# A change to a kernel

A Trainium2 kernel in raw Bass. Each change is traced through the code before it is run; then its result is given, and at the end why.

## The inputs

From the reference program:

~~~python
kernel_name = 'mk_perceiver_d1_seqx_r8_2c7224'
~~~

The reference program's inputs, by name, type and shape:

~~~text
x: float32 [64, 64, 128]
ctx_1024: float32 [64, 128, 128]
mask_Bx1x1xS2_ik0: int32 [64, 1, 1, 128]
L0_xattn_Wq: float32 [128, 128]
L0_xattn_bq: float32 [128]
L0_xattn_Wk: float32 [128, 128]
L0_xattn_bk: float32 [128]
L0_xattn_Wv: float32 [128, 128]
L0_xattn_bv: float32 [128]
L0_xattn_Wo: float32 [128, 128]
L0_xattn_bo: float32 [128]
L0_attn_Wq: float32 [128, 512]
L0_attn_Wk: float32 [128, 512]
L0_attn_Wv: float32 [128, 128]
L0_attn_Wg: float32 [128, 128]
L0_attn_Wgk1: float32 [128, 16]
L0_attn_Wgk2: float32 [16, 512]
L0_attn_bgk2: float32 [512]
L0_attn_Wo: float32 [128, 128]
L0_attn_gnw: float32 [32]
L0_ffn_router_w: float32 [128, 8]
L0_ffn_router_b: float32 [8]
L0_ffn_w1: float32 [8, 128, 1024]
L0_ffn_w2: float32 [8, 512, 128]
~~~

## The kernel

This version passes the check below. Parts that the changes do not touch are left out, as marked.

~~~python
from contextlib import ExitStack
import concourse.bass as bass
from concourse import mybir
F32 = mybir.dt.float32
BF16 = mybir.dt.bfloat16
I32 = mybir.dt.int32
ALU = mybir.AluOpType
ACT = mybir.ActivationFunctionType
AX = mybir.AxisListType
P = 128
B, SQ, D = 64, 64, 128
SK = 128
H, DH = 16, 8
EPS = 1e-5
SCALE = DH ** -0.5
MASKED = -1000000000.0
NT = B * SQ // P
NU = 4
ROW = 2 * D + 2
VW = 32
def cross_attention(nc, rows, xres, ident, wts, slots, later, x, ctx_in, mask, Wq, bq, Wk, bk, Wv, bv, Wo, bo, ident_in, heads_in):
    x_t = x.rearrange("(n b) s d -> n (b s) d", b=2)
    ctx_t = ctx_in.rearrange("(n b) k d -> n k b d", b=2)
    mask_t = mask.rearrange("(n b) a c k -> n (a c) (b k)", b=2)
    with ExitStack() as ctx:
        def sb(name, shape, dt=F32):
            return ctx.enter_context(nc.sbuf_tensor(name, shape, dt))
        def psum(name):
            return ctx.enter_context(nc.psum_tensor(name, [P, 512], F32))
        def sem(name):
            return ctx.enter_context(nc.semaphore(name))
# ... lines 32 to 55 left out
        S = [psum("S0"), psum("S1")]
        PT = [psum("PT0"), psum("PT1")]
        TB = psum("TB")
        KO = psum("KO")
        VY = psum("VY")
        OB = psum("OB")
# ... lines 62 to 64 left out
        s = {n: sem(n) for n in (
            "stats_ready", "aggr_ready", "veps_ready", "rstd_ready", "xn_ready", "turned", "turned_out",
            "kv_ready", "kv_out", "q_ready", "q_out", "k_out", "q_spread", "mask_ready", "residual_ready", "logits_ready", "max_ready",
            "dif_ready", "prob_ready", "pt_ready", "pt_out", "pv_ready", "osum_ready", "o_turned", "rc_ready", "on_ready", "ot_ready",
            "ot_out", "y_ready", "x1_ready")}
        NCONST = 11
        block = ctx.enter_context(nc.Block())
        def run(eng, step, tail):
            for i in range(3):
                step(i, i % 2)
            with eng.Fori(3, NT - 3, 2) as i:
                step(i, 1)
                step(i + 1, 0)
            for i in range(NT - 3, NT):
                step(i, i % 2)
            tail(NT)
        def from_(i, k):
            return not isinstance(i, int) or i >= k
        def has(i, k):
            return not isinstance(i, int) or i + k < NT
        def half(i, p):
            return i // 2 if isinstance(i, int) else (i - p) // 2
# ... lines 87 to 91 left out
            def load(i, p):
                sp.dma_start(xres[:, bass.ds(i, 1), :], x_t[bass.ds(i, 1)].rearrange("n p d -> p n d")).then_inc(tile_in[p], 16)
                sp.dma_start(cin[:, p], ctx_t[bass.ds(i, 1)].rearrange("n k b d -> k (n b) d")).then_inc(tile_in[p], 16)
                if True:
                    sp.dma_start(mki[0:1, p, :], mask_t[bass.ds(i, 1)].rearrange("n a c -> (n a) c")).then_inc(tile_in[p], 16)
# ... lines 97 to 105 left out
        def _(pool):
# ... lines 107 to 111 left out
            nc.gpsimd.memset(pad[:, :], 0.0).then_inc(ones_set, 1)
            pool.wait_ge(ones_set, 5)
            nc.gpsimd.memset(pad[:, 2 * D:2 * D + 1].bitcast(I32), 1 << 20).then_inc(ones_set, 1)
            pool.wait_ge(ones_set, 6)
            pool.dma_start(slots.rearrange("(n p) w -> p n w", p=P),
                           pad[:, :].rearrange("p (a w) -> p a w", a=1).broadcast_to([P, slots.shape[0] // P, ROW])).then_inc(wts["cleared"], 16)
            pool.wait_ge(const_in, 16 * NCONST)
            def power(i, p):
                pool.wait_ge(s["veps_ready"], i + 1)
                nc.gpsimd.tensor_tensor(rstd[:, p:p + 1], veps[:, p:p + 1], halfs[:, :], ALU.pow).then_inc(s["rstd_ready"], 1)
            def prepare(i, p):
                pool.wait_ge(tile_in[p], 48 * (half(i, p) + 1))
                if from_(i, 2):
                    pool.wait_ge(s["logits_ready"], NU * (i - 1))
                pool.wait_ge(s["stats_ready"], i + 1)
                pool.wait_ge(s["xn_ready"], i + 1)
                nc.gpsimd.tensor_tensor(xres[:, bass.ds(i, 1), :], xres[:, bass.ds(i, 1), :],
                                        bor[:, :].rearrange("p (n d) -> p n d", n=1), ALU.add).then_inc(s["residual_ready"], 1)
                nc.gpsimd.tensor_scalar(mkb[:, p, :], mki[:, p, :], MASKED, None, ALU.mult).then_inc(s["mask_ready"], 1)
            def spread(i, p):
                pool.wait_ge(s["q_out"], i + 1)
                if from_(i, 2):
                    pool.wait_ge(s["logits_ready"], NU * (i - 1))
                for b in range(2):
                    nc.gpsimd.tensor_tensor(
                        qm[:, p, b, :, :],
                        qt[:, p, SQ * b:SQ * b + SQ].rearrange("p (a c) -> p a c", a=1).broadcast_to([P, H, SQ]),
                        heads[:, :].rearrange("p (c a) -> p c a", a=1).broadcast_to([P, H, SQ]),
                        ALU.mult).then_inc(s["q_spread"], 1)
            power(0, 0)
            prepare(0, 0)
            power(1, 1)
            prepare(1, 1)
            spread(0, 0)
            for i in range(2, 4):
                spread(i - 1, 1 - i % 2)
                power(i, i % 2)
                prepare(i, i % 2)
            with pool.Fori(4, NT - 1, 2) as i:
                for p in range(2):
                    spread(i + p - 1, 1 - p)
                    power(i + p, p)
                    prepare(i + p, p)
            spread(NT - 1, 1)
        @block.scalar
        def _(act):
            for dst, src in ((bqc[:, :], bq.rearrange("(p a) -> p a", a=1)), (bkc[:, :], bk.rearrange("(p a) -> p a", a=1)),
                             (bvr[:, :], bv.rearrange("(a n) -> a n", a=1).broadcast_to([P, P])),
                             (bor[:, :], bo.rearrange("(a n) -> a n", a=1).broadcast_to([P, D]))):
                act.dma_start(dst, src).then_inc(const_in, 16)
            wo_v = Wo.rearrange("(j t d) n -> t j d n", j=8, t=2)
            for t in range(2):
                act.dma_start(wo2[:, t, :], wo_v[t]).then_inc(const_in, 16)
            act.preload_act_table_set("natural_log_exp_and_others")
            for dst, src in later:
                act.dma_start(dst, src).then_inc(wts["loaded"], 16)
            def exp(i, u):
                n = NU * i + u
                act.wait_ge(s["dif_ready"], n + 1)
                if from_(i, 1):
                    act.wait_ge(s["pt_ready"], n - 3)
                nc.scalar.activation(prob[:, u, :], dif[:, u, :], ACT.Exp).then_inc(s["prob_ready"], 1)
            def evacuate(i, u):
                n = NU * i + u
                act.wait_ge(s["pt_ready"], n + 1)
                if from_(i, 1):
                    act.wait_ge(s["pv_ready"], n - 3)
                nc.scalar.activation(pts[:, u, :], PT[u % 2][:, :], ACT.Copy).then_inc(s["pt_out"], 1)
            def turned_out(i, p):
                act.wait_ge(s["turned"], i + 1)
                if from_(i, 2):
                    act.wait_ge(s["q_ready"], i - 1)
                nc.scalar.activation(xt[:, p, :], TB[:, 0:384], ACT.Copy).then_inc(s["turned_out"], 1)
            def k_out(i, p):
                act.wait_ge(s["kv_ready"], i + 1)
                if from_(i, 2):
                    act.wait_ge(s["logits_ready"], NU * (i - 1))
                nc.scalar.activation(kt[:, p, :], KO[:, 0:256], ACT.Identity, bias=bkc[:, :]).then_inc(s["k_out"], 1)
            def q_out(i, p):
                act.wait_ge(s["q_ready"], i + 1)
                if from_(i, 2):
                    act.wait_ge(s["q_spread"], 2 * (i - 1))
                nc.scalar.activation(qt[:, p, :], TB[:, 384:512], ACT.Identity, bias=bqc[:, :]).then_inc(s["q_out"], 1)
            def ot_out(i):
                act.wait_ge(s["ot_ready"], i + 1)
                if from_(i, 1):
                    act.wait_ge(s["y_ready"], i)
                nc.scalar.activation(ot[:, :, :, :], KO[0:64, 256:512].rearrange("p (b t q) -> p t b q", b=2, t=2),
                                     ACT.Copy).then_inc(s["ot_out"], 1)
            def o_out(i):
                act.wait_ge(s["pv_ready"], NU * (i + 1))
                if from_(i, 1):
                    act.wait_ge(s["o_turned"], i)
                nc.scalar.activation(osum[:, :], OB[:, :], ACT.Copy).then_inc(s["osum_ready"], 1)
            def step(i, p):
                if from_(i, 1):
                    exp(i - 1, 3)
                    evacuate(i - 1, 2)
                if has(i, 1):
                    turned_out(i + 1, 1 - p)
                if from_(i, 2):
                    ot_out(i - 2)
                exp(i, 0)
                if from_(i, 1):
                    evacuate(i - 1, 3)
                if has(i, 1):
                    q_out(i + 1, 1 - p)
                exp(i, 1)
                if has(i, 1):
                    k_out(i + 1, 1 - p)
                evacuate(i, 0)
                if from_(i, 1):
                    o_out(i - 1)
                exp(i, 2)
                evacuate(i, 1)
            def tail(i):
                exp(i - 1, 3)
                evacuate(i - 1, 2)
                ot_out(i - 2)
                evacuate(i - 1, 3)
                o_out(i - 1)
                ot_out(i - 1)
            turned_out(0, 0)
            k_out(0, 0)
            q_out(0, 0)
            run(act, step, tail)
        @block.vector
        def _(dve):
            def unit(i, u):
                n = NU * i + u
                lg = S[u % 2][:, :].rearrange("p (c k) -> p c k", k=SK)
                dve.wait_ge(s["logits_ready"], n + 1)
                nc.vector.tensor_reduce(mx[:, u % 2, :], lg, AX.X, ALU.max).then_inc(s["max_ready"], 1)
                dve.wait_ge(s["max_ready"], n + 1)
                if from_(i, 1):
                    dve.wait_ge(s["prob_ready"], n - 3)
                nc.vector.tensor_tensor(dif[:, u, :].rearrange("p (c k) -> p c k", k=SK), lg,
                                        mx[:, u % 2, :].rearrange("p (c a) -> p c a", a=1).broadcast_to([P, 4, SK]),
                                        ALU.subtract).then_inc(s["dif_ready"], 1)
            def norm(i, p):
                dve.wait_ge(tile_in[p], 48 * (half(i, p) + 1))
                xin = xres[:, bass.ds(i, 1), :]
                nc.vector.bn_stats(stats[:, p, :], xin.rearrange("p n d -> p (n d)")).then_inc(s["stats_ready"], 1)
                dve.wait_ge(s["stats_ready"], i + 1)
            def aggregate(i, p):
                nc.vector.bn_aggr(aggr[:, p, :], stats[:, p, :]).then_inc(s["aggr_ready"], 1)
                dve.wait_ge(s["aggr_ready"], i + 1)
                nc.vector.tensor_scalar(veps[:, p:p + 1], aggr[:, p, 1:2], EPS, None, ALU.add).then_inc(s["veps_ready"], 1)
            def scale(i, p):
                dve.wait_ge(s["rstd_ready"], i + 1)
                if from_(i, 2):
                    dve.wait_ge(s["turned"], i - 1)
                nc.vector.tensor_scalar(xn[:, p, :].rearrange("p (n d) -> p n d", n=1), xres[:, bass.ds(i, 1), :],
                                        aggr[:, p, 0:1], rstd[:, p:p + 1], ALU.subtract, ALU.mult).then_inc(s["xn_ready"], 1)
            def kv_out(i, p):
                dve.wait_ge(s["kv_ready"], i + 1)
                if from_(i, 2):
                    dve.wait_ge(s["pv_ready"], NU * (i - 1))
                for b in range(2):
                    nc.vector.tensor_tensor(vx[:, p, b, :, 0:16],
                                            VY[:, P * b:P * b + P].rearrange("p (j w) -> p j w", j=8),
                                            bvr[:, :].rearrange("p (j w) -> p j w", j=8), ALU.add).then_inc(s["kv_out"], 1)
            def divide(i):
                dve.wait_ge(s["o_turned"], i + 1)
                if from_(i, 1):
                    dve.wait_ge(s["ot_ready"], i)
                nc.vector.reciprocal(rc[:, :].rearrange("p (b u j) -> p b u j", b=2, j=2), o_ps[:, :, :, :, 16]).then_inc(s["rc_ready"], 1)
                dve.wait_ge(s["rc_ready"], i + 1)
                for t in range(2):
                    r = slice(64 * t, 64 * t + 64)
                    for b in range(2):
                        nc.vector.tensor_tensor(on[r, b, :].rearrange("p (u j d) -> p u j d", u=NU, j=2), o_ps[r, b, :, :, 8 * t:8 * t + 8],
                                                rc[r, 8 * b:8 * b + 8].rearrange("p (u j a) -> p u j a", j=2, a=1).broadcast_to([64, NU, 2, 8]),
                                                ALU.mult).then_inc(s["on_ready"], 1)
            def add(i):
                dve.wait_ge(s["y_ready"], i + 1)
                dve.wait_ge(s["residual_ready"], i + 1)
                nc.vector.tensor_tensor(xres[:, bass.ds(i, 1), :], VY[:, 256:384].rearrange("p (n d) -> p n d", n=1),
                                        xres[:, bass.ds(i, 1), :], ALU.add).then_inc(s["x1_ready"], 1)
            def step(i, p):
                unit(i, 0)
                if has(i, 2):
                    norm(i + 2, p)
                unit(i, 1)
                if has(i, 1):
                    kv_out(i + 1, 1 - p)
                unit(i, 2)
                if has(i, 2):
                    aggregate(i + 2, p)
                if from_(i, 2):
                    add(i - 2)
                if has(i, 2):
                    scale(i + 2, p)
                unit(i, 3)
                if from_(i, 1):
                    divide(i - 1)
            def tail(i):
                add(i - 2)
                divide(i - 1)
                add(i - 1)
            dve.wait_ge(const_in, 16 * NCONST)
            dve.wait_ge(ones_set, 4)
            for i in range(2):
                norm(i, i)
                aggregate(i, i)
                scale(i, i)
            kv_out(0, 0)
            run(dve, step, tail)
        @block.tensor
        def _(pe):
            def logits(i, u, p):
                n = NU * i + u
                if u == 0:
                    pe.wait_ge(s["q_spread"], 2 * (i + 1))
                    pe.wait_ge(s["k_out"], i + 1)
                    pe.wait_ge(s["mask_ready"], i + 1)
                if from_(i, 1) or u >= 2:
                    pe.wait_ge(s["dif_ready"], n - 1)
                nc.tensor.matmul(S[u % 2][:, :], onesb[:, :],
                                 mkb[:, p, :].rearrange("p (b a k) -> p b a k", b=2, a=1).broadcast_to([P, 2, 2, SK]),
                                 start=True, stop=False)
                for b in range(2):
                    for jj in range(2):
                        c = (2 * b + jj) * SK
                        last = nc.tensor.matmul(S[u % 2][:, c:c + SK],
                                                qm[:, p, b, 4 * u + 2 * jj:4 * u + 2 * jj + 2, :].rearrange("p c q -> p (c q)"),
                                                kt[:, p, SK * b:SK * b + SK], start=False, stop=(b == 1 and jj == 1))
                last.then_inc(s["logits_ready"], 1)
            def turn_prob(i, u):
                n = NU * i + u
                pe.wait_ge(s["prob_ready"], n + 1)
                if from_(i, 1) or u >= 2:
                    pe.wait_ge(s["pt_out"], n - 1)
                for c in range(4):
                    last = nc.tensor.transpose(PT[u % 2][:, c * P:c * P + P], prob[:, u, c * P:c * P + P], ident[:, :])
                last.then_inc(s["pt_ready"], 1)
            def values(i, u, p):
                n = NU * i + u
                pe.wait_ge(s["pt_out"], n + 1)
                if u == 0:
                    pe.wait_ge(s["kv_out"], 2 * (i + 1))
                if u == 0 and from_(i, 1):
                    pe.wait_ge(s["on_ready"], 4 * i)
                for b in range(2):
                    for jj in range(2):
                        k = 2 * b + jj
                        last = nc.tensor.matmul(OB[32 * k:32 * k + 32, u * P:u * P + P], vx[:, p, b, 2 * u + jj, :],
                                                pts[:, u, k * P:k * P + P], start=True, stop=True, tile_position=(0, 32 * k))
                last.then_inc(s["pv_ready"], 1)
            def turn_sums(i):
                pe.wait_ge(s["osum_ready"], i + 1)
                for u in range(NU):
                    last = nc.tensor.transpose(OB[:, u * P:u * P + P], osum[:, u * P:u * P + P], ident[:, :])
                last.then_inc(s["o_turned"], 1)
            def turn(i, p):
                pe.wait_ge(s["xn_ready"], i + 1)
                pe.wait_ge(tile_in[p], 48 * (half(i, p) + 1))
                if from_(i, 1):
                    pe.wait_ge(s["q_out"], i)
                for b in range(2):
                    nc.tensor.transpose(TB[:, b * P:b * P + P], cin[:, p, b, :], ident[:, :])
                nc.tensor.transpose(TB[:, 256:384], xn[:, p, :], ident[:, :]).then_inc(s["turned"], 1)
            def keys_values(i, p):
                pe.wait_ge(s["turned_out"], i + 1)
                if from_(i, 1):
                    pe.wait_ge(s["kv_out"], 2 * i)
                    pe.wait_ge(s["k_out"], i)
                if from_(i, 3):
                    pe.wait_ge(s["ot_out"], i - 2)
                if from_(i, 4):
                    pe.wait_ge(s["x1_ready"], i - 3)
                nc.tensor.matmul(KO[:, 0:256], wk[:, :], xt[:, p, 0:256], start=True, stop=True)
                for b in range(2):
                    last = nc.tensor.matmul(VY[:, b * P:b * P + P], xt[:, p, b * P:b * P + P], wv[:, :],
                                            start=True, stop=True)
                last.then_inc(s["kv_ready"], 1)
            def queries(i, p):
                pe.wait_ge(s["turned_out"], i + 1)
                nc.tensor.matmul(TB[:, 384:512], wq[:, :], xt[:, p, 256:384], start=True, stop=True).then_inc(s["q_ready"], 1)
            def output_divided(i):
                pe.wait_ge(s["on_ready"], 4 * (i + 1))
                pe.wait_ge(s["k_out"], (i + 3) if has(i, 2) else NT)
            def turn_output(i):
                for b in range(2):
                    last = nc.tensor.transpose(KO[0:64, 256 + b * P:384 + b * P], on[:, b, :], ident[:, :])
                last.then_inc(s["ot_ready"], 1)
            def project(i):
                pe.wait_ge(s["ot_out"], i + 1)
                pe.wait_ge(s["kv_out"], 2 * (i + 4) if has(i, 3) else 2 * NT)
                for t in range(2):
                    last = nc.tensor.matmul(VY[:, 256:384], ot[:, t, :, :].rearrange("p b q -> p (b q)"), wo2[:, t, :],
                                            start=(t == 0), stop=(t == 1))
                last.then_inc(s["y_ready"], 1)
            def step(i, p):
                logits(i, 0, p)
                if from_(i, 2):
                    output_divided(i - 2)
                if from_(i, 1):
                    turn_prob(i - 1, 2)
                if from_(i, 2):
                    turn_output(i - 2)
                if from_(i, 1):
                    values(i - 1, 0, 1 - p)
                if has(i, 1):
                    turn(i + 1, 1 - p)
                logits(i, 1, p)
                if from_(i, 1):
                    turn_prob(i - 1, 3)
                    values(i - 1, 1, 1 - p)
                if has(i, 1):
                    queries(i + 1, 1 - p)
                    keys_values(i + 1, 1 - p)
                if from_(i, 1):
                    values(i - 1, 2, 1 - p)
                logits(i, 2, p)
                turn_prob(i, 0)
                if from_(i, 1):
                    values(i - 1, 3, 1 - p)
                if from_(i, 2):
                    project(i - 2)
                logits(i, 3, p)
                turn_prob(i, 1)
                if from_(i, 1):
                    turn_sums(i - 1)
            def tail(i):
                output_divided(i - 2)
                turn_prob(i - 1, 2)
                turn_output(i - 2)
                values(i - 1, 0, 1)
                values(i - 1, 1, 1)
                turn_prob(i - 1, 3)
                values(i - 1, 2, 1)
                project(i - 2)
                values(i - 1, 3, 1)
                turn_sums(i - 1)
                output_divided(i - 1)
                turn_output(i - 1)
                project(i - 1)
            pe.wait_ge(const_in, 16 * NCONST)
            pe.wait_ge(ones_set, 4)
            turn(0, 0)
            keys_values(0, 0)
            queries(0, 0)
            run(pe, step, tail)
def linear_attention(nc, xres, ident, wts):
    HG, DK, DV, LR = 4, 128, 32, 16
    NB = B * SQ // 512
    T4 = 512 // P
    with ExitStack() as ctx:
        def sb(name, shape, dt=F32):
            return ctx.enter_context(nc.sbuf_tensor(name, shape, dt))
        def psum(name):
            return ctx.enter_context(nc.psum_tensor(name, [P, 512], F32))
        def sem(name):
            return ctx.enter_context(nc.semaphore(name))
# ... lines 467 to 482 left out
        Z, Q, K, A, O, T, U, V = (psum("g" + n) for n in "ZQKAOTUV")
# ... lines 484 to 489 left out
        NSET = 7
        block = ctx.enter_context(nc.Block())
        def run(eng, step, tail):
            for c in range(3):
                step(c)
            with eng.Fori(3, NB - 2, 1) as c:
                step(c)
            step(NB - 2)
            step(NB - 1)
            tail(NB)
        def from_(c, k):
            return c >= k if isinstance(c, int) else k <= 3
        def has(c, k):
            return c + k < NB if isinstance(c, int) else k <= 2
        def cols(t, c):
            return t[:, bass.ds(c, 1), :].rearrange("p a n -> p (a n)")
        @block.gpsimd
        def _(pool):
# ... lines 508 to 513 left out
            def keep(c):
                pool.wait_ge(s["turned_out"], c + 1)
                nc.gpsimd.tensor_copy(cols(xt, c), xs[:, :]).then_inc(s["x_kept"], 1)
            def power(c):
                pool.wait_ge(s["veps_ready"], c + 1)
                nc.gpsimd.tensor_tensor(rstd[:, :], veps[:, :], halfs[:, 0:T4], ALU.pow).then_inc(s["rstd_ready"], 1)
            def total(n, par):
                pool.wait_ge(s["log_ready"], n + 1)
                nc.gpsimd.tensor_tensor(neg[:, par, :], neg[:, par, :], mag[:, par, :], ALU.add).then_inc(s["tot_ready"], 1)
            def gate_total(c):
                pool.wait_ge(s["glog_ready"], c + 1)
                nc.gpsimd.tensor_tensor(gneg[:, :], gneg[:, :], gmag[:, :], ALU.add).then_inc(s["gsum_ready"], 1)
            def rms_power(c):
                pool.wait_ge(s["meps_ready"], c + 1)
                nc.gpsimd.tensor_tensor(rms[:, :], meps[:, :], halfs[:, :], ALU.pow).then_inc(s["rms_ready"], 1)
            def step(c):
                for h in range(HG):
                    if h == 3 and from_(c, 1):
                        rms_power(c - 1)
                    if h == 0 or has(c, 1):
                        total(HG * c + h + 3, (h + 1) % 2)
                    if h == 0 and has(c, 1):
                        keep(c + 1)
                    if h == 1 and has(c, 2):
                        power(c + 2)
                    if h == 2 and has(c, 1):
                        gate_total(c + 1)
            power(0)
            power(1)
            keep(0)
            gate_total(0)
# ... lines 545 to 548 left out
        def _(act):
            def turned_out(c):
                act.wait_ge(s["turned"], c + 1)
                if from_(c, 1):
                    act.wait_ge(s["v_ready"], c)
                    act.wait_ge(s["x_kept"], c)
                nc.scalar.activation(xs[:, :], T[:, :], ACT.Copy).then_inc(s["turned_out"], 1)
            def low_out(c):
                act.wait_ge(s["low_ready"], c + 1)
                nc.scalar.activation(low[0:LR, bass.ds(c, 1), :].rearrange("p a n -> p (a n)"), T[0:LR, :], ACT.Copy).then_inc(s["low_out"], 1)
            def v_out(c):
                act.wait_ge(s["v_ready"], c + 1)
                nc.scalar.activation(val[:, bass.ds(c, 1), :, :].rearrange("p a t n -> p (a t n)"), V[:, :], ACT.Copy).then_inc(s["v_out"], 1)
            def front(n, par):
                act.wait_ge(s["z_ready"], n + 1)
                if not isinstance(n, int) or n >= 2:
                    act.wait_ge(s["cum_ready"], n - 1)
                nc.scalar.activation(neg[:, par, :], Z[:, :], ACT.Relu, scale=-1.0)
                nc.scalar.activation(mag[:, par, :], Z[:, :], ACT.Abs).then_inc(s["mag_ready"], 1)
                act.wait_ge(s["mag_ready"], n + 1)
                nc.scalar.activation(mag[:, par, :], mag[:, par, :], ACT.Exp, scale=-1.0).then_inc(s["exp_ready"], 1)
                act.wait_ge(s["exp_ready"], n + 1)
                nc.scalar.activation(mag[:, par, :], mag[:, par, :], ACT.Ln, bias=1.0).then_inc(s["log_ready"], 1)
            def back(n, par):
                act.wait_ge(s["cum_ready"], n + 1)
                if not isinstance(n, int) or n >= 2:
                    act.wait_ge(s["ki_ready"], n - 1)
                nc.scalar.activation(decay[:, par, :], cum[:, par, :], ACT.Exp, scale=-1.0 / 16).then_inc(s["decay_ready"], 1)
                nc.scalar.activation(grow[:, par, :], cum[:, par, :], ACT.Exp, scale=1.0 / 16).then_inc(s["grow_ready"], 1)
            def gate_front(c):
                act.wait_ge(s["gate_ready"], c + 1)
                if from_(c, 1):
                    act.wait_ge(s["silu_ready"], c)
                nc.scalar.activation(gneg[:, :], T[:, :], ACT.Relu, scale=-1.0)
                nc.scalar.activation(gmag[:, :], T[:, :], ACT.Abs).then_inc(s["gmag_ready"], 1)
                act.wait_ge(s["gmag_ready"], c + 1)
                nc.scalar.activation(gmag[:, :], gmag[:, :], ACT.Exp, scale=-1.0).then_inc(s["gexp_ready"], 1)
                act.wait_ge(s["gexp_ready"], c + 1)
                nc.scalar.activation(gmag[:, :], gmag[:, :], ACT.Ln, bias=1.0).then_inc(s["glog_ready"], 1)
            def gate_sigmoid(c):
                act.wait_ge(s["gsum_ready"], c + 1)
                nc.scalar.activation(gneg[:, :], gneg[:, :], ACT.Exp, scale=-1.0).then_inc(s["gsig_ready"], 1)
            def o_out(c):
                act.wait_ge(s["o_ready"], HG * (c + 1))
                if from_(c, 1):
                    act.wait_ge(s["ot_ready"], c)
                    act.wait_ge(s["ms_ready"], c)
                nc.scalar.activation(on[:, :], O[:, :], ACT.Copy).then_inc(s["o_out"], 1)
                act.wait_ge(s["o_out"], c + 1)
                nc.scalar.activation(sq[:, :], on[:, :], ACT.Square).then_inc(s["sq_ready"], 1)
            def step(c):
                for h in range(HG):
                    n = HG * c + h
                    if h == 1 and has(c, 1):
                        low_out(c + 1)
                    if h == 3 and has(c, 1):
                        v_out(c + 1)
                    if h < 3 or has(c, 1):
                        back(n + 1, (h + 1) % 2)
                    if h == 0 and has(c, 1):
                        turned_out(c + 1)
                    if h == 2 and from_(c, 1):
                        o_out(c - 1)
                    if h == 0 or has(c, 1):
                        front(n + 3, (h + 1) % 2)
                    if h == 2 and has(c, 1):
                        gate_front(c + 1)
                    if h == 3 and has(c, 1):
                        gate_sigmoid(c + 1)
            turned_out(0)
# ... lines 619 to 628 left out
        def _(dve):
            def norm(c):
                for t in range(T4):
                    last = nc.vector.bn_stats(stats[:, t, :], xres[:, bass.ds(c * T4 + t, 1), :].rearrange("p n d -> p (n d)"))
                last.then_inc(s["stats_ready"], 1)
                dve.wait_ge(s["stats_ready"], c + 1)
            def aggregate(c):
                for t in range(T4):
                    last = nc.vector.bn_aggr(aggr[:, t, :], stats[:, t, :])
                last.then_inc(s["aggr_ready"], 1)
                dve.wait_ge(s["aggr_ready"], c + 1)
                nc.vector.tensor_scalar(veps[:, :], aggr[:, :, 1], EPS, None, ALU.add).then_inc(s["veps_ready"], 1)
            def unit(n, par, c):
                dve.wait_ge(s["decay_ready"], n + 1)
                dve.wait_ge(s["q_ready"], n + 1)
                if not isinstance(n, int) or n >= 2:
                    dve.wait_ge(s["a_ready"], n - 1)
                nc.vector.scalar_tensor_tensor(out=qg[:, par, :], in0=Q[:, :], scalar=DK ** -0.5, in1=decay[:, par, :],
                                               op0=ALU.mult, op1=ALU.mult).then_inc(s["qg_ready"], 1)
                dve.wait_ge(s["grow_ready"], n + 1)
                dve.wait_ge(s["k_ready"], n + 1)
                if not isinstance(n, int) or n >= 1:
                    dve.wait_ge(s["a_ready"], n)
                if not isinstance(n, int) or n >= 3:
                    dve.wait_ge(s["o_ready"], n - 2)
                nc.vector.tensor_tensor(ki[:, par, :], K[:, :], grow[:, par, :], ALU.mult).then_inc(s["ki_ready"], 1)
            def scan(n, par):
                dve.wait_ge(s["tot_ready"], n + 1)
                if not isinstance(n, int) or n >= 2:
                    dve.wait_ge(s["grow_ready"], n - 1)
                nc.vector.tensor_tensor_scan(cum[:, par, :], reset[:, :], neg[:, par, :], 0.0, ALU.mult, ALU.add).then_inc(s["cum_ready"], 1)
            def mask(n, par):
                nc.vector.copy_predicated(am[:, par, :].rearrange("p (t i) -> p t i", t=T4),
                                          wts["causal"][:, :].rearrange("p (a i) -> p a i", a=1).broadcast_to([P, T4, P]),
                                          A[:, :].rearrange("p (t i) -> p t i", t=T4)).then_inc(s["am_ready"], 1)
            def make_silu(c):
                dve.wait_ge(s["gsig_ready"], c + 1)
                nc.vector.tensor_tensor(cols(silu, c), T[:, :], gneg[:, :], ALU.mult).then_inc(s["silu_ready"], 1)
            def mean_square(c):
                dve.wait_ge(s["sq_ready"], c + 1)
                nc.vector.tensor_reduce(ms[:, :], sq[:, :].rearrange("p (a v) -> p a v", v=DV), AX.X, ALU.add).then_inc(s["ms_ready"], 1)
                dve.wait_ge(s["ms_ready"], c + 1)
                nc.vector.tensor_scalar(meps[:, :], ms[:, :], 1.0 / DV, EPS, ALU.mult, ALU.add).then_inc(s["meps_ready"], 1)
            def over_rms(c):
                dve.wait_ge(s["rms_ready"], c + 1)
                nc.vector.tensor_tensor(on[:, :].rearrange("p (a v) -> p a v", v=DV), on[:, :].rearrange("p (a v) -> p a v", v=DV),
                                        rms[:, :].rearrange("p (a b) -> p a b", b=1).broadcast_to([P, 16, DV]),
                                        ALU.mult).then_inc(s["on_ready"], 1)
            def gate(c):
                dve.wait_ge(s["ot_ready"], c + 1)
                dve.wait_ge(s["silu_ready"], c + 1)
                if from_(c, 1):
                    dve.wait_ge(s["y_ready"], c)
                nc.vector.scalar_tensor_tensor(out=og[:, :], in0=U[:, :], scalar=wts["gnw"][:, :], in1=cols(silu, c),
                                               op0=ALU.mult, op1=ALU.mult).then_inc(s["og_ready"], 1)
            def add(c):
                dve.wait_ge(s["y_ready"], c + 1)
                xb = xres[:, bass.ds(c * T4, T4), :]
                nc.vector.tensor_tensor(xb, V[:, :].rearrange("p (t n) -> p t n", t=T4), xb, ALU.add).then_inc(s["x2_ready"], 1)
            def scale(c):
                dve.wait_ge(s["rstd_ready"], c + 1)
                if from_(c, 1):
                    dve.wait_ge(s["turned"], c)
                for t in range(T4):
                    last = nc.vector.tensor_scalar(xn[:, t:t + 1, :], xres[:, bass.ds(c * T4 + t, 1), :],
                                                   aggr[:, t, 0:1], rstd[:, t:t + 1], ALU.subtract, ALU.mult)
                last.then_inc(s["xn_ready"], 1)
            def step(c):
                for h in range(HG):
                    n = HG * c + h
                    if h < 3 or has(c, 1):
                        scan(n + 1, (h + 1) % 2)
                    unit(n, h % 2, c)
                    if h > 0 or from_(c, 1):
                        mask(n - 1, (h + 1) % 2)
                    if h == 0 and from_(c, 2):
                        over_rms(c - 2)
                    if h == 2 and from_(c, 2):
                        gate(c - 2)
                    if h == 0 and has(c, 2):
                        norm(c + 2)
                    if h == 1 and has(c, 2):
                        aggregate(c + 2)
                    if h == 2:
                        if has(c, 2):
                            scale(c + 2)
                        if from_(c, 1):
                            mean_square(c - 1)
                    if h == 3:
                        if has(c, 1):
                            make_silu(c + 1)
                        if from_(c, 2):
                            add(c - 2)
            def tail(c):
                dve.wait_ge(s["a_ready"], HG * c)
                dve.wait_ge(s["o_ready"], HG * c - 2)
                mask(HG * c - 1, 1)
                over_rms(c - 2)
                gate(c - 2)
                mean_square(c - 1)
                add(c - 2)
                over_rms(c - 1)
                gate(c - 1)
                add(c - 1)
            dve.wait_ge(s["set_up"], NSET)
            dve.wait_ge(wts["loaded"], wts["nload"])
            for c in range(2):
                norm(c)
                aggregate(c)
                scale(c)
            make_silu(0)
# ... lines 740 to 742 left out
        def _(pe):
            def turn(c):
                pe.wait_ge(s["xn_ready"], c + 1)
                if from_(c, 1):
                    pe.wait_ge(s["silu_ready"], c)
                for t in range(T4):
                    last = nc.tensor.transpose(T[:, t * P:t * P + P], xn[:, t, :], ident[:, :])
                last.then_inc(s["turned"], 1)
            def gate_low_rank(c):
                pe.wait_ge(s["turned_out"], c + 1)
                nc.tensor.matmul(T[0:LR, :], wts["wgk1"][:, :], xs[:, :], start=True, stop=True).then_inc(s["low_ready"], 1)
            def gate_values(c):
                pe.wait_ge(s["low_out"], c + 1)
                nc.tensor.matmul(T[:, :], wts["wg"][:, :], xs[:, :], start=True, stop=True).then_inc(s["gate_ready"], 1)
                if from_(c, 4) or not isinstance(c, int):
                    pe.wait_ge(s["x2_ready"], c - 3)
                if from_(c, 1):
                    pe.wait_ge(s["v_out"], c)
                for t in range(T4):
                    last = nc.tensor.matmul(V[:, t * P:t * P + P], xs[:, t * P:t * P + P], wts["wv"][:, :], start=True, stop=True)
                last.then_inc(s["v_ready"], 1)
            def log_gates(c, h):
                nc.tensor.matmul(Z[:, :], wts["wgk2"][:, h * P:h * P + P], cols(low, c), start=True, stop=True).then_inc(s["z_ready"], 1)
            def queries(n, c, h):
                if h == 0:
                    pe.wait_ge(s["x_kept"], c + 1)
                if not isinstance(n, int) or n >= 1:
                    pe.wait_ge(s["qg_ready"], n)
                nc.tensor.matmul(Q[:, :], wts["wq"][:, h * P:h * P + P], cols(xt, c), start=True, stop=True).then_inc(s["q_ready"], 1)
            def keys(n, c, h):
                if not isinstance(n, int) or n >= 1:
                    pe.wait_ge(s["ki_ready"], n)
                if h == 0 or has(c, 1):
                    pe.wait_ge(s["mag_ready"], n + 3)
                    if h == 1:
                        pe.wait_ge(s["low_out"], c + 2)
                nc.tensor.matmul(K[:, :], wts["wk"][:, h * P:h * P + P], cols(xt, c), start=True, stop=True).then_inc(s["k_ready"], 1)
            def products(n, par):
                pe.wait_ge(s["ki_ready"], n + 1)
                if not isinstance(n, int) or n >= 1:
                    pe.wait_ge(s["am_ready"], n)
                for t in range(T4):
                    r = slice(t * P, t * P + P)
                    last = nc.tensor.matmul(A[:, r], ki[:, par, r], qg[:, par, r], start=True, stop=True)
                last.then_inc(s["a_ready"], 1)
            def outputs(n, par, c, h):
                pe.wait_ge(s["am_ready"], n + 1)
                if h == 0 and from_(c, 1):
                    pe.wait_ge(s["o_out"], c)
                for t in range(T4):
                    last = nc.tensor.matmul(O[:, t * P + h * DV:t * P + h * DV + DV], am[:, par, t * P:t * P + P],
                                            val[:, bass.ds(c, 1), t, h * DV:h * DV + DV].rearrange("p a v -> p (a v)"),
                                            start=True, stop=True)
                last.then_inc(s["o_ready"], 1)
            def turn_output(c):
                pe.wait_ge(s["on_ready"], c + 1)
                if from_(c, 1):
                    pe.wait_ge(s["og_ready"], c)
                for t in range(T4):
                    last = nc.tensor.transpose(U[:, t * P:t * P + P], on[:, t * P:t * P + P], ident[:, :])
                last.then_inc(s["ot_ready"], 1)
            def project(c):
                pe.wait_ge(s["og_ready"], c + 1)
                pe.wait_ge(s["v_out"], c + 4 if not isinstance(c, int) or c + 4 < NB else NB)
                if isinstance(c, int) and c >= NB - 2:
                    pe.wait_ge(s["x2_ready"], c)
                for t in range(T4):
                    last = nc.tensor.matmul(V[:, t * P:t * P + P], og[:, t * P:t * P + P], wts["wo"][:, :], start=True, stop=True)
                last.then_inc(s["y_ready"], 1)
            def step(c):
                for h in range(HG):
                    n = HG * c + h
                    queries(n, c, h)
                    if h > 0 or from_(c, 1):
                        products(n - 1, (h + 1) % 2)
                    if h == 0 and has(c, 1):
                        turn(c + 1)
                    keys(n, c, h)
                    if h == 0:
                        log_gates(c, 3)
                    elif has(c, 1):
                        log_gates(c + 1, h - 1)
                    if h > 1:
                        outputs(n - 2, h % 2, c, h - 2)
                    elif from_(c, 1):
                        outputs(n - 2, h % 2, c - 1, h + 2)
                    if h == 0 and has(c, 1):
                        gate_low_rank(c + 1)
                    if h == 1 and has(c, 1):
                        gate_values(c + 1)
                    if h == 3 and from_(c, 2):
                        project(c - 2)
                    if h == 1 and from_(c, 2):
                        turn_output(c - 2)
            def tail(c):
                products(HG * c - 1, 1)
                outputs(HG * c - 2, 0, c - 1, 2)
                outputs(HG * c - 1, 1, c - 1, 3)
                turn_output(c - 2)
                project(c - 2)
                turn_output(c - 1)
                project(c - 1)
# ... lines 845 to 856 left out
def experts(nc, rows, xres, ident, wts, slots, out):
    NE, F = 8, 512
    NS = (B * SQ + NE * (P - 1)) // P
    FC = F // P
    DEEP = 6
# ... lines 862 to 864 left out
    with ExitStack() as ctx:
        def sb(name, shape, dt=F32):
            return ctx.enter_context(nc.sbuf_tensor(name, shape, dt))
        def psum(name):
            return ctx.enter_context(nc.psum_tensor(name, [P, 512], F32))
        def sem(name):
            return ctx.enter_context(nc.semaphore(name))
# ... lines 872 to 888 left out
        XT, AT, Y, LG = psum("eXT"), psum("eAT"), psum("eY"), psum("eLG")
        HA, HG = [psum("eHA0"), psum("eHA1")], [psum("eHG0"), psum("eHG1")]
# ... lines 891 to 897 left out
        def run(eng, step, tail):
            for j in range(DEEP):
                step(j, j, 0)
            with eng.Fori(1, (NS - 1) // DEEP, 1) as r:
                for b in range(DEEP):
                    step(r * DEEP + b, b, r)
            for j in range(NS - (NS - 1) % DEEP - 1, NS):
                step(j, j % DEEP, j // DEEP)
            tail(NS)
        def from_(j, k):
            return j >= k if isinstance(j, int) else True
        def has(j, k):
            return j + k < NS if isinstance(j, int) else True
        @block.sync
        def _(sp):
            def load(j, b, r):
                if from_(j, DEEP):
                    sp.wait_ge(stored[b], 16 * r)
                sp.dma_start(sx[:, b, :], slot_rows[bass.ds(j, 1)].rearrange("n p w -> (n p) w")).then_inc(sx_in[b], 16)
            sp.wait_ge(s["scattered"], 16 * NT)
            run(sp, load, lambda j: None)
# ... lines 919 to 936 left out
            def store(j, b, r):
                pool.wait_ge(s["fin_ready"], j + 1)
                pool.sem_inc(s["passed"], 1)
                nc.gpsimd.indirect_dma_start(
                    out=out_rows, out_offset=bass.IndirectOffsetOnAxis(ap=sx[:, b, 2 * D:2 * D + 1].bitcast(I32), axis=0),
                    in_=fin[:, b, :], in_offset=None, bounds_check=last_token, oob_is_err=False).then_inc(stored[b], 16)
            def all_stored(j):
                for b in range(DEEP):
                    pool.wait_ge(stored[b], 16 * ((NS - b + DEEP - 1) // DEEP))
# ... lines 946 to 956 left out
            def turned_out(j, p):
                act.wait_ge(s["sx_turned"], j + 1)
                if from_(j, 2):
                    act.wait_ge(s["h_ready"], j - 1)
                nc.scalar.activation(sxt[:, p, :], XT[:, 0:P], ACT.Copy).then_inc(s["sx_out"], 1)
            def silu(j, p):
                act.wait_ge(s["h_ready"], j + 1)
                if from_(j, 2):
                    act.wait_ge(s["act_ready"], j - 1)
                nc.scalar.activation(act_a[:, p, :], HA[p][:, :], ACT.Silu).then_inc(s["silu_ready"], 1)
            def at_out(j, p):
                act.wait_ge(s["at_ready"], j + 1)
                if from_(j, 2):
                    act.wait_ge(s["y_ready"], j - 1)
                nc.scalar.activation(act_t[:, p, :, :], AT[:, :].rearrange("p (c k) -> p c k", c=FC), ACT.Copy).then_inc(s["at_out"], 1)
            def step(j, b, r):
                p = b % 2
                if has(j, 1):
                    turned_out(j + 1, 1 - p)
                if from_(j, 1):
                    at_out(j - 1, 1 - p)
                silu(j, p)
# ... lines 979 to 981 left out
        def _(dve):
            for c in range(NB):
# ... lines 984 to 990 left out
                dve.wait_ge(s["aggr_ready"], c + 1)
                nc.vector.tensor_scalar(veps[:, :], aggr[:, :, 1], EPS, None, ALU.add).then_inc(s["veps_ready"], 1)
                dve.wait_ge(s["rstd_ready"], c + 1)
                for t in range(T4):
# ... lines 995 to 998 left out
            def then(ins):
                done[0] += 1
                ins.then_inc(s["chain"], 1)
                dve.wait_ge(s["chain"], done[0])
            def over(ap, shape):
                return ap.broadcast_to(shape)
# ... lines 1005 to 1041 left out
            def gate(j, p):
                dve.wait_ge(s["silu_ready"], j + 1)
                if from_(j, 2):
                    dve.wait_ge(s["at_ready"], j - 1)
                nc.vector.tensor_tensor(act_h[:, p, :], HG[p][:, :], act_a[:, p, :], ALU.mult).then_inc(s["act_ready"], 1)
            def finish(j, b, r):
                dve.wait_ge(s["y_ready"], j + 1)
                dve.wait_ge(sx_in[b], 16 * (r + 1))
                if from_(j, DEEP):
                    dve.wait_ge(stored[b], 16 * r)
                nc.vector.scalar_tensor_tensor(out=fin[:, b, :], in0=Y[:, 0:D], scalar=sx[:, b, 2 * D + 1:2 * D + 2],
                                               in1=sx[:, b, D:2 * D], op0=ALU.mult, op1=ALU.add).then_inc(s["fin_ready"], 1)
            def step(j, b, r):
                if from_(j, 2):
                    finish(j - 2, (b - 2) % DEEP, r if b >= 2 else r - 1)
                gate(j, b % 2)
            def tail(j):
                finish(j - 2, (NS - 2) % DEEP, (NS - 2) // DEEP)
                finish(j - 1, (NS - 1) % DEEP, (NS - 1) // DEEP)
# ... lines 1061 to 1078 left out
            nc.tensor.matmul(LG[:, 0:256], wts["before"][:, :], hot[:, :, :].rearrange("p t e -> p (t e)"), start=True, stop=True)
# ... lines 1080 to 1082 left out
            def turn(j, b, r):
                pe.wait_ge(sx_in[b], 16 * (r + 1))
                if from_(j, 1):
                    pe.wait_ge(s["sx_out"], j)
                nc.tensor.transpose(XT[:, 0:P], sx[:, b, 0:D], ident[:, :]).then_inc(s["sx_turned"], 1)
            def up(j, p):
                e = pe.value_load(whoi[0:1, bass.ds(j, 1)], min_val=0, max_val=NE - 1)
                pe.wait_ge(s["sx_out"], j + 1)
                if from_(j, 2):
                    pe.wait_ge(s["act_ready"], j - 1)
                nc.tensor.matmul(HA[p][:, :], sxt[:, p, :], wts["w1"][:, bass.ds(e, 1), 0:F].rearrange("p a f -> p (a f)"),
                                 start=True, stop=True)
                nc.tensor.matmul(HG[p][:, :], sxt[:, p, :], wts["w1"][:, bass.ds(e, 1), F:2 * F].rearrange("p a f -> p (a f)"),
                                 start=True, stop=True).then_inc(s["h_ready"], 1)
            def turn_act(j, p):
                pe.wait_ge(s["act_ready"], j + 1)
                if from_(j, 1):
                    pe.wait_ge(s["at_out"], j)
                for f in range(FC):
                    last = nc.tensor.transpose(AT[:, f * P:f * P + P], act_h[:, p, f * P:f * P + P], ident[:, :])
                last.then_inc(s["at_ready"], 1)
            def down(j, p):
                e = pe.value_load(whoi[0:1, bass.ds(j, 1)], min_val=0, max_val=NE - 1)
                pe.wait_ge(s["at_out"], j + 1)
                if from_(j, 1):
                    pe.wait_ge(s["fin_ready"], j)
                for f in range(FC):
                    last = nc.tensor.matmul(Y[:, 0:D], act_t[:, p, f, :], wts["w2"][:, bass.ds(e, 1), f, :].rearrange("p a n -> p (a n)"),
                                            start=(f == 0), stop=(f == FC - 1))
                last.then_inc(s["y_ready"], 1)
            def step(j, b, r):
                p = b % 2
                if has(j, 1):
                    turn(j + 1, (b + 1) % DEEP, r if b < DEEP - 1 else r + 1)
                up(j, p)
                if from_(j, 1):
                    turn_act(j - 1, 1 - p)
                if from_(j, 2):
                    down(j - 2, p)
            def tail(j):
                down(j - 2, (NS - 2) % 2)
                turn_act(j - 1, (NS - 1) % 2)
                down(j - 1, (NS - 1) % 2)
            turn(0, 0, 0)
            run(pe, step, tail)
def layer(nc, t, out):
    NE, F = 8, 512
    NS = (B * SQ + NE * (P - 1)) // P
    slots = nc.dram_tensor("slots", (NS * P, ROW), F32).ap()
    with ExitStack() as ctx:
        def sb(name, shape, dt=F32):
            return ctx.enter_context(nc.sbuf_tensor(name, shape, dt))
# ... lines 1135 to 1141 left out
               "before": sb("before", [P, P]), "all": sb("all", [P, P]), "tiles": sb("tiles", [P, NS]),
# ... lines 1143 to 1151 left out
        wts["loaded"] = ctx.enter_context(nc.semaphore("weights_loaded"))
        wts["cleared"] = ctx.enter_context(nc.semaphore("slots_cleared"))
# ... lines 1154 to 1158 left out
def kernel(**inputs):
# ... lines 1160 to 1177 left out
    for n, a in arrays.items():
        feeds[f"in_{n}_dram"] = a
        t[n] = nc.dram_tensor(f"in_{n}_dram", a.shape, mybir.dt.from_np(a.dtype), kind="ExternalInput").ap()
    out = nc.dram_tensor("out_0_dram", (B, SQ, D), F32, kind="ExternalOutput").ap()
# ... lines 1182 to 1184 left out
~~~

## The check

Each version is built for the chip and then run in the instruction-level simulator with its race detector on. The run must end, and the outputs must be finite and agree with the reference within bounds. A version can fail by a data race, a semaphore race, a deadlock, NaN or inf, wrong values, a read of memory that it has not written, or a refusal by the build. The simulator fills memory that was never written with NaN and refuses most reads of bytes that still belong to an earlier tile.

## Change 1, to the kernel above

~~~diff
--- before.py
+++ after.py
@@ -133,24 +133,24 @@
                 if from_(i, 2):
                     pool.wait_ge(s["logits_ready"], NU * (i - 1))
                 for b in range(2):
+                    if b and from_(i, 1) and has(i, 1):
+                        power(i + 1, 1 - p)
                     nc.gpsimd.tensor_tensor(
                         qm[:, p, b, :, :],
                         qt[:, p, SQ * b:SQ * b + SQ].rearrange("p (a c) -> p a c", a=1).broadcast_to([P, H, SQ]),
                         heads[:, :].rearrange("p (c a) -> p c a", a=1).broadcast_to([P, H, SQ]),
                         ALU.mult).then_inc(s["q_spread"], 1)
             power(0, 0)
+            power(1, 1)
             prepare(0, 0)
-            power(1, 1)
             prepare(1, 1)
             spread(0, 0)
             for i in range(2, 4):
                 spread(i - 1, 1 - i % 2)
-                power(i, i % 2)
                 prepare(i, i % 2)
             with pool.Fori(4, NT - 1, 2) as i:
                 for p in range(2):
                     spread(i + p - 1, 1 - p)
-                    power(i + p, p)
                     prepare(i + p, p)
             spread(NT - 1, 1)
         @block.scalar
@@ -209,11 +209,11 @@
                     evacuate(i - 1, 2)
                 if has(i, 1):
                     turned_out(i + 1, 1 - p)
+                exp(i, 0)
+                if from_(i, 1):
+                    evacuate(i - 1, 3)
                 if from_(i, 2):
                     ot_out(i - 2)
-                exp(i, 0)
-                if from_(i, 1):
-                    evacuate(i - 1, 3)
                 if has(i, 1):
                     q_out(i + 1, 1 - p)
                 exp(i, 1)
@@ -293,18 +293,18 @@
                 if has(i, 2):
                     norm(i + 2, p)
                 unit(i, 1)
+                if has(i, 2):
+                    aggregate(i + 2, p)
                 if has(i, 1):
                     kv_out(i + 1, 1 - p)
                 unit(i, 2)
                 if has(i, 2):
-                    aggregate(i + 2, p)
+                    scale(i + 2, p)
+                unit(i, 3)
+                if from_(i, 1):
+                    divide(i - 1)
                 if from_(i, 2):
                     add(i - 2)
-                if has(i, 2):
-                    scale(i + 2, p)
-                unit(i, 3)
-                if from_(i, 1):
-                    divide(i - 1)
             def tail(i):
                 add(i - 2)
                 divide(i - 1)
@@ -398,23 +398,24 @@
             def project(i):
                 pe.wait_ge(s["ot_out"], i + 1)
                 pe.wait_ge(s["kv_out"], 2 * (i + 4) if has(i, 3) else 2 * NT)
+                if not has(i, 2):
+                    pe.wait_ge(s["x1_ready"], i)
                 for t in range(2):
                     last = nc.tensor.matmul(VY[:, 256:384], ot[:, t, :, :].rearrange("p b q -> p (b q)"), wo2[:, t, :],
                                             start=(t == 0), stop=(t == 1))
                 last.then_inc(s["y_ready"], 1)
             def step(i, p):
                 logits(i, 0, p)
-                if from_(i, 2):
-                    output_divided(i - 2)
                 if from_(i, 1):
                     turn_prob(i - 1, 2)
-                if from_(i, 2):
-                    turn_output(i - 2)
-                if from_(i, 1):
                     values(i - 1, 0, 1 - p)
                 if has(i, 1):
                     turn(i + 1, 1 - p)
+                if from_(i, 2):
+                    output_divided(i - 2)
                 logits(i, 1, p)
+                if from_(i, 2):
+                    turn_output(i - 2)
                 if from_(i, 1):
                     turn_prob(i - 1, 3)
                     values(i - 1, 1, 1 - p)
@@ -427,9 +428,9 @@
                 turn_prob(i, 0)
                 if from_(i, 1):
                     values(i - 1, 3, 1 - p)
+                logits(i, 3, p)
                 if from_(i, 2):
                     project(i - 2)
-                logits(i, 3, p)
                 turn_prob(i, 1)
                 if from_(i, 1):
                     turn_sums(i - 1)
~~~

### Trace

1. The diff, hunk by hunk.
   - Pool `spread`: `power(i + 1, 1 - p)` goes between the b=0 and b=1 products. `power(1, 1)` moves before `prepare(0, 0)`, and the separate `power` calls go. Touches rstd, veps, `veps_ready`, `rstd_ready`, `q_spread`.
   - ACT `step`: `ot_out(i-2)` moves behind `exp(i,0)` and `evacuate(i-1,3)`. Touches KO, ot.
   - DVE `step`: `aggregate(i+2)` moves before `kv_out`, and `add(i-2)` moves last. Touches stats, aggr, veps, VY, xres.
   - PE `project`: a new wait on `x1_ready` for the last two tiles.
   - PE `step`: `output_divided` and `turn_output` (KO) move later, and `project` (VY) moves behind `logits(i,3)`.

2. Is every power issued once, with the right slot? NT = 32. Powers 0 and 1 are explicit, and `spread(0)` skips because of `from_(i, 1)`. `spread(1,1)` issues power(2,0) and `spread(2,0)` issues power(3,1). In the Fori (4..30), `spread(i+p-1, 1-p)` issues power(i+p, p), ending at 31. `spread(31,1)` skips by `has(i, 1)`. The total is 32 in order, so `rstd_ready` counts hold.

3. Can rstd be overwritten while scale reads it? power(i+2) sits in spread(i+1), after prepare(i+1), which waits `xn_ready` ≥ i+2, so scale(i) is complete. For power(2), `prepare(1, 1)` waited for 2. veps: aggregate(i+2) follows scale(i), which waited `rstd_ready` ≥ i+1. Both close. In the prologue, power(1) needs aggregate(1), which needs scale(0), which needs only power(0).

4. Does power inside spread make a cycle? In spread(i) it waits for aggregate(i+1), in DVE step i-1 after unit(i-1,1). That unit needs logits(i-1,1), which needs spread(i-1), not spread(i). For spread(1), aggregate(2) needs logits(0,1), served by spread(0). scale(i+2) in DVE step i needs power(i+2), behind q_out(i+1). That needs queries(i+1) on PE, before logits(i,2), with nothing from unit(i,3). No cycle.

5. KO: turn_output(i-2) writes it in PE step i, after `output_divided` waited `k_out` ≥ i+1, so k_out(i) is complete. The earlier reader ot_out(i-3) was awaited by keys_values(i) in step i-1, `ot_out` ≥ i-2. At step 31, keys_values(31) had waited 29, covering ot_out(28). In the tail, project(29) and project(30) waited 30 and 31. keys_values(i+1) still waits `ot_out` ≥ i-1 before writing KO.

6. Does the ACT move block PE? PE reaches keys_values(i+1) after turn_output(i-2), turn_prob(i-1,3) and values(i-1,1). ACT's evacuate(i-1,3) needs that turn_prob and pv_ready of values(i-2,3), both earlier. ot_out(i-2) then completes. Its `y_ready` ≥ i-2 comes from project(i-3), in PE step i-1.

7. DVE against PE. kv_out(i+1) needs `pv_ready` ≥ 4i, so values(i-1,3), which precedes logits(i,3). PE reaches it with logits(i,2) needing only unit(i,0). logits(i,3) needs unit(i,1), before kv_out. project(i-2) then waits `kv_out` ≥ 2(i+2), satisfied. add(i-2) at the end of DVE step i needs project(i-2), and divide(i-1) needs turn_sums(i-1) and turn_output(i-2), all in PE step i. No cycle.

8. VY with the late add. In the middle, i = 10: keys_values(11) waits `x1_ready` ≥ 8, so add(7) is complete before VY writes and project(8). For keys_values(3), no add exists: project(0) comes later in step 2. keys_values(4) waits 1.

9. What protects project(29), step 31, from add(28), now at the end of DVE step 30? `has(29, 2)` is true, so the new wait is absent. kv_out(31) came before add(28), and keys_values(31) covered only add(27). But logits(31,2), n = 126, waits `dif_ready` ≥ 125, set by unit(31,0), which follows add(28) on DVE. The Trainium skill's PSUM page gives strict FIFO for VectorE, and its VectorE page says the next op starts only after the pipe empties absent overlap of unheld ops. unit(31,0) is two ops with a `max_ready` wait between. logits(31,2) precedes project(29) on PE, so this closes.

10. Tail: project(30) waits `x1_ready` ≥ 30, so add(29), last in DVE step 31. It needs project(29) and turn_sums(30), both in PE step 31. project(31) waits 31, so add(30), first in the DVE tail, needing project(30). Both waits can be met, and both are needed.

11. Remaining buffers. OB: `values` keeps its own `on_ready` ≥ 4i wait. on: divide(i-1) waits `ot_ready` ≥ i-1. TB waits are unchanged. project's two accumulating matmuls stay adjacent in VY. stats is rewritten by norm(i+2) after aggregate(i) waited `aggr_ready`. The load waits are left out; their producers keep their tile order.

12. Forecast: a pass. The riskiest access is project(29) writing VY after the moved add(28), closed by `pe.wait_ge(s["dif_ready"], n - 1)` in logits(31,2). The tail is closed by the added `x1_ready` wait. Residual risk is how strictly the race detector treats DVE order in step 9.

Verdict before the run: it passes the check (chance of passing: 88 in 100).

### Result

The version passed the check.

## Why change 1 passed

A near version failed with a data race:

~~~text
PsumBankConflict: PSUM bank conflict (core 0): PE WRITE(VY) and the earlier DVE READ(VY) both use PSUM bank 6, partitions 0-31, and nothing orders them: the earlier instruction is DVE instruction #633 and engine PE is only synchronized with DVE instructions through #632.
Prior Instruction I-1067 : DVE TensorTensor wait:S[residual_ready]>=30 out=[dt.float32@rows_set+7610:[[8256, 128], [1, 128]]] in=[dt.float32@VY_set+256:[[512, 128], [1, 128]], dt.float32@rows_set+7610:[[8256, 128], [1, 128]]] op=AluOpType.add  update:S[x1_ready]++1
[cut]
~~~

From that version to this one:

~~~diff
--- before.py
+++ after.py
@@ -399,4 +399,6 @@
                 pe.wait_ge(s["ot_out"], i + 1)
                 pe.wait_ge(s["kv_out"], 2 * (i + 4) if has(i, 3) else 2 * NT)
+                if not has(i, 2):
+                    pe.wait_ge(s["x1_ready"], i)
                 for t in range(2):
                     last = nc.tensor.matmul(VY[:, 256:384], ot[:, t, :, :].rearrange("p b q -> p (b q)"), wo2[:, t, :],
~~~

The weakest place is `project(30)` in the PE tail, which writes `VY[:, 256:384]` while DVE's `add(29)` may still be reading it. In the kernel before the change, `add(i - 2)` stood before `divide(i - 1)`. `output_divided(30)` waits `on_ready` ≥ 124, which only `divide(30)` completes, so that wait also covered `add(29)`. The change puts `add(i - 2)` behind `divide(i - 1)`, and the same wait no longer reaches it.

The line that keeps it right is `pe.wait_ge(s["x1_ready"], i)` under `if not has(i, 2)`: `project(30)` waits for 30 adds, `add(29)` among them. The near version differs only by lacking these two lines. Its message names a PE write of VY and a DVE add with `wait:S[residual_ready]>=30`, which is `add(29)`; PE was synchronized only through the DVE instruction just before it. That the writer is `project(30)` is likely, since the PE instruction is cut.

Earlier tiles keep cover: `keys_values` waits `x1_ready`, and `project(29)` follows `logits(31,2)`, whose `dif_ready` ≥ 125 comes from an op behind `add(28)` in DVE's strict FIFO.

The rule is the message's own: a PE access to a bank must be ordered after DVE's earlier access. The Trainium skill's PSUM page agrees, by bank × quadrant.

The trace in hindsight. The forecast was right. Step 10 decided it, by tying `project(30)` to `add(29)`; step 9 closed the neighbouring case `project(29)`.

Step 10 is false in "both are needed": `project(31)` is already covered, because `output_divided(31)` waits `on_ready` ≥ 128 from `divide(31)`, which follows `add(30)` in the DVE tail. Only the wait for `project(30)` is needed.

Step 5 is false in "In the tail, project(29)": it runs in step 31, ahead of the tail; its `ot_out` ≥ 30 still protects `turn_output(30)`.

The pass settles for the checker the doubt in step 12 about counting a later DVE instruction as cover for `add(28)`. It settles nothing about a chip, which was not run. The load waits in step 11 rested on left-out lines.

To carry over. When a reader of a PSUM bank moves behind the instruction whose semaphore the next writer waits on, recheck every writer, above all in the tail where the steady-state waits stop, for a wait that still reaches the moved read.
